# A change to a kernel

A Trainium2 kernel in Tile for eight cores. Each change is traced through the code before it is run; then its result is given, and at the end why.

## The inputs

From the reference program:

~~~python
kernel_name = 'mk_cond_resid_d1_seqx_r2_324d77'
_drawn_inputs = setup_float32
def setup_float32(seed: int=0):
    np.random.seed(seed)
    _w = jnp.asarray
    def _rec_inputs():
        import jax
        import jax.numpy as jnp
        _rk = jax.random.key(0)
        x = 7.22e-05 + 1 * jax.random.normal(jax.random.fold_in(_rk, 1), (16, 512, 1024), jnp.float32)
        _lenS = 512 - jax.random.randint(jax.random.fold_in(_rk, 7), (16,), 0, max(1, 512 // 4) + 1, jnp.int32)
        _lenS2 = 512 - jax.random.randint(jax.random.fold_in(_rk, 8), (16,), 0, max(1, 512 // 4) + 1, jnp.int32)
        cond_2048 = jax.random.bernoulli(jax.random.fold_in(_rk, 11), 0.5063, (16, 1024)).astype(jnp.float32)
        return (x, cond_2048)
    x, cond_2048 = _rec_inputs()
    def _L0_cond_setup():
        import jax, jax.numpy as jnp
        import numpy as np
        NH = 8
        NEG = -1e+30
        key = jax.random.key(0)
        k1, k2, k3, k4 = jax.random.split(key, 4)
        B, D, T = (4, 512, 1024)
        x = jax.random.normal(k1, (B, D, T), dtype=jnp.float32)
        mask = jax.random.randint(k2, (B, T), 0, 2).astype(jnp.float32)
        lim = float(np.sqrt(6.0 / (D + D)))
        Wq = jax.random.uniform(k3, (D, D), dtype=jnp.float32, minval=-lim, maxval=lim)
        Wo = jax.random.uniform(k4, (D, D), dtype=jnp.float32, minval=-lim, maxval=lim)
        return {'x': x, 'mask': mask, 'Wq': Wq, 'Wo': Wo}
    _L0_cond_all = _L0_cond_setup()
    _L0_cond_in = {k: v for k, v in _L0_cond_all.items() if k in ('Wq', 'Wo')}
    del _L0_cond_all
    return {'x': x, 'cond_2048': cond_2048, 'L0_cond_Wq': _L0_cond_in['Wq'], 'L0_cond_Wo': _L0_cond_in['Wo']}
def setup_float32(seed=0):
    import zlib
    import numpy as np
    out = dict(_drawn_inputs(seed))
    spreads = {}
    factors = {}
    for name, (base, spread) in spreads.items():
        noise = np.random.default_rng([zlib.crc32(name.encode()), seed]).standard_normal(out[name].shape)
        drawn = base * np.exp(spread * noise) if base else spread * noise
        out[name] = jnp.asarray(drawn.astype(out[name].dtype))
    for name, factor in factors.items():
        out[name] = (out[name] * factor).astype(out[name].dtype)
    return out
def setup_inputs():
    return {k: jnp.asarray(v).astype(jnp.bfloat16) for k, v in setup_float32(0).items()}
~~~

## The kernel

This version passes the check below.

~~~python
import numpy as np
from concourse import mybir
from concourse.libnrt import get_dma_mask_from_physical, logical_to_physical_core_id
BF = mybir.dt.bfloat16
F16 = mybir.dt.float16
F32 = mybir.dt.float32
I32 = mybir.dt.int32
U16 = mybir.dt.uint16
U32 = mybir.dt.uint32
AF = mybir.ActivationFunctionType
ALU = mybir.AluOpType
AX = mybir.AxisListType
ET = mybir.EngineType
NB = 2
H = 8
DK = 64
D = 512
T = 1024
NS = 576
NSG = 641
MCOL = NSG
UCOL = 0
SCALE = 0.125
QC = [[(0, 192), (192, 192), (384, 192)]] * 2
TC = [[(0, 304), (304, 352), (656, 368)]] * 2
TG = [[306, 354, 372]] * 2
NSW = 128
def input_shard_spec():
    return {
        "x": (("core_a", "core_b", "hbm"), None, None),
        "cond_2048": (("core_a", "core_b", "hbm"), None),
    }
def _consts():
    p = np.arange(128)
    cols = {}
    parts = []
    at = 0
    def put(name, a):
        nonlocal at
        a = np.asarray(a, dtype=np.float32)
        cols[name] = (at, at + a.shape[1])
        parts.append(a)
        at += a.shape[1]
    put("ident", np.eye(128))
    put("upper", (p[:, None] < p[None, :]))
    put("half", np.stack([np.broadcast_to(((p % 16) // 8 == h)[None, :], (128, 128)) for h in range(2)], 1).reshape(128, 256))
    put("sel", np.stack([(p[:, None] == 2 * np.arange(64)[None, :] + h) for h in range(2)], 1).reshape(128, 128))
    put("iota16", np.broadcast_to(np.arange(16)[None], (128, 16)))
    ic = np.concatenate([np.arange(36), np.arange(32, 36), [0]])
    put("iotac", np.broadcast_to(ic[None], (128, 41)))
    put("tval", p[:, None] * 8 + np.arange(8)[None])
    put("slot", np.stack([p, 128 + p, 256 + p, 384 + p, 512 + p % 64], 1))
    return np.concatenate(parts, 1).astype(np.float16), cols
def kernel(tc, ins, outs):
    nc = tc.nc
    out = outs[0]
    x_in, m_in, wq_in, wo_in = ins["x"], ins["cond_2048"], ins["L0_cond_Wq"], ins["L0_cond_Wo"]
    carr, cc_cols = _consts()
    ctab = nc.inline_tensor(carr)
    from contextlib import ExitStack
    es = ExitStack()
    with es:
        recvp = es.enter_context(tc.sbuf_pool(name="recv", bufs=1))
        cp = es.enter_context(tc.sbuf_pool(name="const", bufs=1))
        wp = es.enter_context(tc.sbuf_pool(name="work", bufs=1))
        xp = es.enter_context(tc.sbuf_pool(name="xi", bufs=5))
        bp = es.enter_context(tc.sbuf_pool(name="batch", bufs=2))
        pp = es.enter_context(tc.sbuf_pool(name="probs", bufs=4))
        ps_s = es.enter_context(tc.psum_pool(name="ps_s", bufs=2))
        ps_v = es.enter_context(tc.psum_pool(name="ps_v", bufs=2))
        ps_m = es.enter_context(tc.psum_pool(name="ps_m", bufs=2))
        NCH = NB * 6
        recv = [recvp.tile([128, 7, 2 * TC[k // 6][k // 2 % 3][1]], BF, name=f"recv{k}") for k in range(NCH - 4)]
        for k, old in ((8, 2), (9, 3), (10, 4), (11, 5)):
            recv.append(recv[old][:, :, 0:2 * TC[1][k // 2 % 3][1]])
        mk = cp.tile([128, NB, 8], BF, name="mk")
        ct = cp.tile([128, carr.shape[1]], F16, name="ct")
        xs = [wp.tile([128, 4, T], BF, name=f"x{b}") for b in range(NB)]
        wq = xp.tile([128, 4, D], BF, name="wq", tag="xi")
        wo = xp.tile([128, 4, D], BF, name="wo", tag="xi")
        with tc.manual_schedule(engines={ET.SP}):
            nc.sync.dma_start(out=mk[:], in_=m_in.rearrange("b (p j) -> p b j", j=8))
            nc.sync.dma_start(out=ct[:], in_=ctab[:, :])
            for pr in range(2):
                nc.sync.dma_start(out=xs[0][:, 2 * pr:2 * pr + 2], in_=x_in[0, 256 * pr:256 * (pr + 1), :].rearrange("(a p) t -> p a t", p=128))
                nc.sync.dma_start(out=wq[:, :, 256 * pr:256 * pr + 256], in_=wq_in.rearrange("(a p) i -> p a i", p=128)[:, :, 256 * pr:256 * pr + 256])
            for pr in range(2):
                nc.sync.dma_start(out=xs[1][:, 2 * pr:2 * pr + 2], in_=x_in[1, 256 * pr:256 * (pr + 1), :].rearrange("(a p) t -> p a t", p=128))
            nc.sync.dma_start(out=wo[:], in_=wo_in.rearrange("(a p) i -> p a i", p=128))
        def cst(name, lo=0, hi=None):
            a, b = cc_cols[name]
            return ct[:, a + lo:(b if hi is None else a + hi)]
        junk = cp.tile([128, 128], BF, name="junk")
        nc.vector.memset(junk[:].bitcast(U32), 0)
        one8 = cp.tile([128, 8], F32, name="one8")
        nc.vector.memset(one8[:], 1.0)
        onem = cp.tile([128, 128], F16, name="onem")
        nc.vector.memset(onem[:], 1.0)
        ident = cp.tile([128, 128], BF, name="ident")
        wqT = cp.tile([128, 4, D], BF, name="wqT")
        woT = cp.tile([128, 4, D], BF, name="woT")
        V = [wp.tile([128, 5, 4, 130], BF, name=f"V{b}") for b in range(NB)]
        qT = [wp.tile([128, 4, NS], BF, name=f"qT{b}") for b in range(NB)]
        oc = [wp.tile([128, 2, NS + 1, 2], BF, name=f"oc{b}") for b in range(NB)]
        def clear_pads(b):
            nc.gpsimd.memset(V[b][:, 4].rearrange("p a b -> p (a b)").bitcast(U32), 0)
        def warm(n):
            for _ in range(n):
                wt = ps_v.tile([128, 512], F32, name="wt", tag="pv")
                nc.tensor.matmul(wt[:], lhsT=junk[:, 0:128], rhs=junk[:].unsqueeze(1).to_broadcast([128, 4, 128]), start=True, stop=True)
        cs = cp.tile([128, NB, 8], F16, name="cs")
        rowtot = cp.tile([128, NB], F16, name="rowtot")
        offs = cp.tile([128, 2, NB], F32, name="offs")
        vi = cp.tile([128, NB, 8], I32, name="vi")
        ab = cp.tile([128, 2, NB, 8], I32, name="ab")
        abf = cp.tile([128, 2, NB, 8], F16, name="abf")
        tm = cp.tile([128, NB, 8], F16, name="tm")
        gidx = [cp.tile([128, 41], U16, name=f"gidx{b}") for b in range(NB)]
        uidx = [[cp.tile([128, -(-TG[b][c] // 16)], U16, name=f"uidx{b}_{c}") for c in range(3)] for b in range(NB)]
        valid = cp.tile([128, NB, 5], F32, name="valid")
        vm = cp.tile([128, NB, 8], F16, name="vm")
        def number_slots():
            for b in range(NB):
                nc.vector.tensor_tensor_scan(out=cs[:, b], data0=one8[:], data1=mk[:, b], initial=0.0, op0=ALU.mult, op1=ALU.add)
            nc.vector.tensor_copy(out=rowtot[:], in_=cs[:, :, 7])
            off = ps_m.tile([128, 2, NB], F32, name="off", tag="m")
            nc.tensor.matmul(off[:, 0], lhsT=cst("upper"), rhs=rowtot[:], start=True, stop=True)
            nc.tensor.matmul(off[:, 1], lhsT=onem[:], rhs=rowtot[:], start=True, stop=True)
            nc.vector.tensor_tensor(out=tm[:], in0=mk[:], in1=cst("tval").unsqueeze(1).to_broadcast([128, NB, 8]), op=ALU.mult)
            nc.vector.tensor_copy(out=ident[:], in_=cst("ident"))
            nc.vector.tensor_copy(out=offs[:], in_=off[:])
            nc.vector.scalar_tensor_tensor(out=vi[:], in0=cs[:], scalar=-1.0, in1=offs[:, 0].unsqueeze(2).to_broadcast([128, NB, 8]), op0=ALU.add, op1=ALU.add)
            nc.vector.tensor_scalar(out=ab[:, 0], in0=vi[:], scalar1=4, scalar2=None, op0=ALU.arith_shift_right)
            nc.vector.tensor_scalar(out=ab[:, 1], in0=vi[:], scalar1=15, scalar2=None, op0=ALU.bitwise_and)
            nc.vector.tensor_copy(out=abf[:], in_=ab[:])
        bmr = [cp.tile([128, 8, 8, 16], F16, name=f"bmr{b}") for b in range(NB)]
        am = [cp.tile([128, 8, 41], F16, name=f"am{b}") for b in range(NB)]
        um = [cp.tile([128, 2, 128], F16, name=f"um{b}") for b in range(NB)]
        def gather_digits(b):
            bm = cp.tile([128, 8, 16], F16, name=f"bm{b}")
            nc.vector.tensor_tensor(out=bm[:], in0=cst("iota16").unsqueeze(1).to_broadcast([128, 8, 16]), in1=abf[:, 1, b].unsqueeze(2).to_broadcast([128, 8, 16]), op=ALU.is_equal)
            nc.vector.tensor_tensor(out=am[b][:], in0=cst("iotac").unsqueeze(1).to_broadcast([128, 8, 41]), in1=abf[:, 0, b].unsqueeze(2).to_broadcast([128, 8, 41]), op=ALU.is_equal)
            nc.vector.tensor_tensor(out=bm[:], in0=bm[:], in1=tm[:, b].unsqueeze(2).to_broadcast([128, 8, 16]), op=ALU.mult)
            nc.vector.tensor_copy(out=bmr[b][:], in_=bm[:].unsqueeze(2).to_broadcast([128, 8, 8, 16]))
        def gather_index_sum(b, gp):
            for j in range(8):
                nc.tensor.matmul(gp, lhsT=bmr[b][:, j].rearrange("p a c -> p (a c)"), rhs=am[b][:, j], start=j == 0, stop=j == 7)
        def output_digits(b):
            nc.vector.scalar_tensor_tensor(out=vm[:, b], in0=vi[:, b], scalar=1.0, in1=mk[:, b], op0=ALU.add, op1=ALU.mult)
            for h in range(2):
                nc.vector.tensor_tensor(out=um[b][:, h].rearrange("p (a j) -> p a j", j=8), in0=vm[:, b].unsqueeze(1).to_broadcast([128, 16, 8]), in1=cst("half", 128 * h, 128 * h + 128).rearrange("p (a j) -> p a j", j=8), op=ALU.mult)
        def gather_index_store(b, gp):
            nc.vector.tensor_copy(out=gidx[b][:], in_=gp)
        def output_index_sum(b, up):
            for h in range(2):
                nc.tensor.matmul(up, lhsT=um[b][:, h], rhs=cst("sel", 64 * h, 64 * h + 64), start=h == 0, stop=h == 1)
        def output_index_store(b, up):
            for c in range(3):
                w = uidx[b][c].shape[1]
                lo = TC[b][c][0] // 16
                top = float(QC[b][c][0] + QC[b][c][1])
                m = min(w, 64 - lo)
                if m < w:
                    nc.vector.memset(uidx[b][c][:], 0)
                nc.vector.tensor_scalar_min(out=uidx[b][c][:, 0:m], in0=up[:, lo:lo + m], scalar1=top)
        def transpose_weight(src, dst, its, acts):
            for it in its:
                tp = ps_m.tile([128, D], BF, name="tp", tag="m")
                for ot in range(4):
                    nc.tensor.transpose(tp[:, 128 * ot:128 * (ot + 1)], src[:, ot, 128 * it:128 * (it + 1)], ident[:])
                if it in acts:
                    nc.scalar.copy(out=dst[:, it], in_=tp[:])
                else:
                    nc.vector.tensor_copy(out=dst[:, it], in_=tp[:])
        xc = [None] * NB
        xsum = [cp.tile([128, 4], F32, name=f"xsum{b}") for b in range(NB)]
        xi = {}
        def interleave(b, dt, act):
            pr, e = dt // 2, dt % 2
            if e == 0:
                xi[b, pr] = xp.tile([128, T, 2], BF, name="xi", tag="xi")
            if act:
                nc.scalar.activation(out=xi[b, pr][:, :, e], in_=xs[b][:, dt], func=AF.Copy, accum_out=xsum[b][:, dt:dt + 1])
            else:
                nc.vector.tensor_scalar(out=xi[b, pr][:, :, e], in0=xs[b][:, dt], scalar1=1.0, scalar2=None, op0=ALU.mult, op1=ALU.add, accum_out=xsum[b][:, dt:dt + 1])
        def gather_x_slot(b):
            xc[b] = bp.tile([128, 2, NSG + 1, 2], BF, name="xc")
        def gather_x(b, pr):
            nc.gpsimd.indirect_copy(
                out=xc[b][:, pr, 0:NSG, :].bitcast(U32).rearrange("p a b -> p (a b)"),
                data=xi[b, pr][:].bitcast(U32).rearrange("p a b -> p (a b)"),
                idxs=gidx[b][:, 0:41], i_know_this_is_slow=True)
        def mark_valid(b):
            nc.vector.tensor_scalar(out=valid[:, b], in0=cst("slot"), scalar1=offs[:, 1, b:b + 1], scalar2=None, op0=ALU.is_lt)
        def valid_columns(b):
            nc.gpsimd.tensor_copy(out=V[b][:, 0:4, :, 0:130:129], in_=valid[:, b, 0:4].unsqueeze(2).unsqueeze(3).to_broadcast([128, 4, 4, 2]))
            for e in range(2):
                r = slice(64 * e, 64 * e + 64)
                nc.gpsimd.tensor_copy(out=V[b][r, 4, :, 129 * e:129 * e + 1], in_=valid[r, b, 4:5].unsqueeze(1).to_broadcast([64, 4, 1]))
        def vproj(b, vp, st, dts):
            for dt in dts:
                nc.tensor.matmul(vp, lhsT=xc[b][:, dt // 2, 128 * st:128 * (st + 1), dt % 2], rhs=wqT[:, dt], start=dt == 0, stop=dt == 3)
        def vstore(b, vp, st, act):
            v3 = vp.rearrange("p (h d) -> p h d", h=4)
            vld = valid[:, b, st:st + 1]
            if st < 4:
                if act:
                    nc.scalar.activation(out=V[b][:, st, :, 1:129], in_=v3, func=AF.Copy, scale=vld)
                else:
                    nc.vector.tensor_scalar(out=V[b][:, st, :, 1:129], in0=v3, scalar1=vld, scalar2=None, op0=ALU.mult)
            else:
                for e in range(2):
                    r = slice(64 * e, 64 * e + 64)
                    nc.vector.tensor_scalar(out=V[b][r, st, :, 1 + 64 * e:65 + 64 * e], in0=v3[r, :, 64 * e:64 * e + 64], scalar1=vld[r], scalar2=None, op0=ALU.mult)
        def transpose_q(b, hp, act):
            tp = (ps_v if act and hp < 2 else ps_m).tile([128, 640], BF, name="tq", tag="pv" if act and hp < 2 else "m")
            for st in range(5):
                nc.tensor.transpose(tp[:, 128 * st:128 * (st + 1)], V[b][:, st, hp, 1:129], ident[:])
            if act and hp % 2 == 0:
                nc.scalar.copy(out=qT[b][:, hp, 0:512], in_=tp[:, 0:512])
            else:
                nc.vector.tensor_copy(out=qT[b][:, hp, 0:512], in_=tp[:, 0:512])
            nc.vector.tensor_copy(out=qT[b][0:64, hp, 512:576], in_=tp[0:64, 512:576])
            nc.vector.tensor_copy(out=qT[b][64:128, hp, 512:576], in_=tp[64:128, 576:640])
        def mean_column(b):
            for pr in range(2):
                nc.vector.tensor_scalar_mul(out=xc[b][:, pr, MCOL, :], in0=xsum[b][:, 2 * pr:2 * pr + 2], scalar1=1.0 / T)
        def uniform_sum(b, qm):
            for mt in range(4):
                for dt in range(4):
                    nc.tensor.matmul(qm[:, mt:mt + 1], lhsT=wqT[:, dt, 128 * mt:128 * (mt + 1)], rhs=xc[b][:, dt // 2, MCOL, dt % 2:dt % 2 + 1], start=dt == 0, stop=dt == 3)
        def uniform_rows(b, qm):
            qms = bp.tile([128, 4], BF, name="qms")
            nc.vector.tensor_copy(out=qms[:], in_=qm)
            return qms
        def uniform_out(b, qms):
            om = ps_m.tile([128, 8], F32, name="om", tag="m")
            for mt in range(4):
                for hp in range(4):
                    nc.tensor.matmul(om[:, mt:mt + 1], lhsT=woT[:, hp, 128 * mt:128 * (mt + 1)], rhs=qms[:, hp:hp + 1], start=hp == 0, stop=hp == 3)
            nc.vector.tensor_copy(out=oc[b][:, :, UCOL, :], in_=om[:, 0:4].rearrange("p (a e) -> p a e", e=2))
        class Chunk:
            def __init__(s, b, c):
                s.b, s.c = b, c
                s.q0, s.qn = QC[b][c]
                s.nt = -(-s.qn // 128)
                s.w = s.qn // s.nt
                s.kpt = min(4, 512 // s.qn)
                s.P = {}
                s.g = {}
                s.ctxT = None
            def units(s):
                u = [(s, hp, k0) for hp in range(4) for k0 in range(0, 4, s.kpt)]
                u.insert(2 if (s.b, s.c) == (0, 0) else 0, (s, -1, 0))
                return u
        def fill(u):
            s, hp, k0 = u
            b, q0, qn = s.b, s.q0, s.qn
            sp = ps_s.tile([128, 2, 512], F32, name="s", tag="s")
            if hp < 0:
                for h, e in ((0, 0), (2, 1), (1, 0), (3, 1), (2, 0), (0, 1), (3, 0), (1, 1)):
                    r = slice(64 * e, 64 * e + 64)
                    nc.tensor.matmul(sp[r, h // 2, (h % 2) * qn:(h % 2 + 1) * qn], lhsT=qT[b][r, h, 512:576], rhs=qT[b][r, h, q0:q0 + qn], start=True, stop=True)
                P = pp.tile([128, 4, qn], BF, name="P4", bufs=2)
                nc.scalar.activation(out=P[:].rearrange("p (a b) q -> p a (b q)", a=2), in_=sp[:, :, 0:2 * qn], func=AF.Exp, scale=SCALE)
                s.P4 = P
            else:
                for kt in range(s.kpt):
                    for e in range(2):
                        r = slice(64 * e, 64 * e + 64)
                        nc.tensor.matmul(sp[:, e, kt * qn:(kt + 1) * qn], lhsT=qT[b][r, hp, 128 * (k0 + kt):128 * (k0 + kt + 1)], rhs=qT[b][r, hp, q0:q0 + qn], start=True, stop=True)
                P = pp.tile([128, 2, s.kpt, qn], BF, name="P", tag="P")
                nc.scalar.activation(out=P[:].rearrange("p e k q -> p e (k q)"), in_=sp[:, :, 0:s.kpt * qn], func=AF.Exp, scale=SCALE)
                s.P[hp, k0] = P
        def pv(s, hp):
            b = s.b
            o2 = ps_v.tile([128, 2, 130], F32, name="pv", tag="pv")
            s.cn = getattr(s, "cn", {})
            cn = s.cn[hp] = bp.tile([128, 2, 2, DK], BF, name="cn")
            rc = bp.tile([128, 2, 2], F32, name="rc")
            nt, w = s.nt, s.w
            for ti in range(nt):
                o = ti * w
                for e in range(2):
                    for kt in range(5):
                        src = s.P[hp, kt // s.kpt * s.kpt][:, e, kt % s.kpt, o:o + w] if kt < 4 else s.P4[:, hp, o:o + w]
                        nc.tensor.matmul(o2[0:w, ti, 65 * e:65 * e + 65], lhsT=src, rhs=V[b][:, kt, hp, 65 * e:65 * e + 65], start=kt == 0, stop=kt == 4)
            nc.vector.reciprocal(rc[0:w, 0:nt], o2[0:w, 0:nt, 0:130:129])
            nc.vector.tensor_tensor(out=cn[0:w, 0:nt], in0=o2[0:w, 0:nt, 1:129].rearrange("p t (e d) -> p t e d", e=2), in1=rc[0:w, 0:nt].unsqueeze(3).to_broadcast([w, nt, 2, DK]), op=ALU.mult)
        def tail(s, hp):
            if s.ctxT is None:
                s.ctxT = bp.tile([128, 4, s.qn], BF, name="ctxT", tag=f"ctxT")
            tp = ps_m.tile([128, s.qn], BF, name="tc", tag="m")
            w = s.w
            for ti in range(s.nt):
                nc.tensor.transpose(tp[:, ti * w:ti * w + w], s.cn[hp][0:w, ti].rearrange("p e d -> p (e d)"), ident[0:w, 0:w])
            nc.vector.tensor_copy(out=s.ctxT[:, hp], in_=tp[:])
        def wo_proj(s, pr):
            b, c, q0, qn = s.b, s.c, s.q0, s.qn
            t0, tw = TC[b][c]
            op = ps_m.tile([128, 2, qn], F32, name="op", tag="m")
            for e in range(2):
                for hp in range(4):
                    nc.tensor.matmul(op[:, e], lhsT=woT[:, hp, 256 * pr + 128 * e:256 * pr + 128 * e + 128], rhs=s.ctxT[:, hp], start=hp == 0, stop=hp == 3)
            nc.vector.tensor_copy(out=oc[b][:, pr, 1 + q0:1 + q0 + qn, :].rearrange("p q e -> p e q"), in_=op[:])
            g = bp.tile([128, TG[b][c], 2], BF, name=f"g{b}{c}", tag="g", bufs=2)
            nc.gpsimd.indirect_copy(
                out=g[:].bitcast(U32).rearrange("p a b -> p (a b)"),
                data=oc[b][:, pr, 0:1 + q0 + qn].bitcast(U32).rearrange("p a b -> p (a b)"),
                idxs=uidx[b][c][:], i_know_this_is_slow=True)
            s.g[pr] = g
        def finish(s, pr):
            b, c = s.b, s.c
            t0, tw = TC[b][c]
            y = bp.tile([128, 2, tw], BF, name=f"y{b}{c}", tag="y", bufs=3)
            nc.vector.tensor_tensor(out=y[:], in0=xs[b][:, 2 * pr:2 * pr + 2, t0:t0 + tw], in1=s.g[pr][:, 0:tw, :].rearrange("p t e -> p e t"), op=ALU.add)
            ship((s.b * 3 + s.c) * 2 + pr, s.b, s.c, pr, y)
        def out_view(core, b, c, pr):
            t0, tw = TC[b][c]
            return out[core * NB + b].rearrange("(a p) t -> p a t", p=128)[:, 2 * pr:2 * pr + 2, t0:t0 + tw]
        link = [None, None]
        links = es.enter_context(ExitStack())
        def open_link(n, ks):
            links.close()
            link[0] = links.enter_context(tc.collective(replica_groups=[list(range(8))], shared_outs=[recv[k][:] for k in ks], sems=len(ks), stream=f"s{n}"))
            link[1] = ks[0]
        def ship(k, b, c, pr, y):
            yf = y[:].rearrange("p a t -> p (a t)")
            if k in (8, 10):
                open_link(k, (k, k + 1))
            cc, sem = link[0], link[0].sems[k - link[1]]
            for arm in tc.SwitchCoreId([ET.Pool, ET.SP], n=NSW):
                me = arm.logical % 8
                root = logical_to_physical_core_id(arm.logical - me, arm.node_id_4)
                if me == 0:
                    cc.wait_entry_barrier(synchronizes=[])
                    tot = 0
                    for r in range(1, 8):
                        ph = logical_to_physical_core_id(arm.logical + r, arm.node_id_4)
                        tot += bin(get_dma_mask_from_physical(ph, root)).count("1")
                    nc.sync.dma_start(out=out_view(0, b, c, pr), in_=y[:])
                    cc.wait_inc(sem, tot, acquire=[recv[k][:]])
                    for r in range(1, 8):
                        nc.sync.dma_start(out=out_view(r, b, c, pr), in_=recv[k][:, r - 1].rearrange("p (a t) -> p a t", a=2))
                else:
                    mask = get_dma_mask_from_physical(int(arm) % 128, root)
                    cc.remote_dma(recv[k][:, me - 1], yf, remote_sem=sem, pid=root % 8, routing_id=arm.pa.rid, dma_engine_mask=mask)
        with tc.manual_schedule(engines={ET.PE, ET.DVE, ET.Activation, ET.Pool}):
            clear_pads(0)
            open_link(0, range(8))
            warm(6)
            number_slots()
            warm(8)
            gather_digits(0)
            gp = ps_m.tile([128, 41], F32, name="gp", tag="m")
            gather_index_sum(0, gp[:])
            gather_index_store(0, gp[:])
            for b in range(NB):
                mark_valid(b)
            interleave(0, 0, True)
            interleave(0, 1, True)
            gather_x_slot(0)
            gather_x(0, 0)
            warm(2)
            transpose_weight(wq, wqT, (0, 1), (1,))
            interleave(0, 2, True)
            interleave(0, 3, False)
            gather_x(0, 1)
            valid_columns(0)
            clear_pads(1)
            valid_columns(1)
            warm(3)
            transpose_weight(wq, wqT, (2, 3), (3,))
            va = [ps_s.tile([128, 2, 512], F32, name="s", tag="s") for _ in range(2)]
            v4 = ps_m.tile([128, D], F32, name="vp", tag="m")
            vps = [va[st // 2][:, st % 2] for st in range(4)] + [v4[:]]
            for st in range(5):
                vproj(0, vps[st], st, (0, 1))
            gather_digits(1)
            for b in range(NB):
                output_digits(b)
            mean_column(0)
            for dt in range(4):
                interleave(1, dt, dt % 2 == 0)
            gather_x_slot(1)
            mean_column(1)
            for st in range(5):
                vproj(0, vps[st], st, (2, 3))
            misc = ps_m.tile([128, 256], F32, name="misc", tag="m")
            gp, ups, qm0 = misc[:, 0:41], [misc[:, 64 + 64 * b:128 + 64 * b] for b in range(NB)], misc[:, 192:196]
            gather_index_sum(1, gp)
            for b in range(NB):
                output_index_sum(b, ups[b])
            uniform_sum(0, qm0)
            for st in range(5):
                vstore(0, vps[st], st, st in (0, 2, 3))
            gather_index_store(1, gp)
            for b in range(NB):
                output_index_store(b, ups[b])
            qms0 = uniform_rows(0, qm0)
            for pr in range(2):
                gather_x(1, pr)
            warm(2)
            chunks = [Chunk(b, c) for b in range(NB) for c in range(3)]
            units = [u for s in chunks for u in s.units()]
            qm = {}
            def vpiece(st):
                vp = ps_m.tile([128, D], F32, name="vp", tag="m")
                vproj(1, vp[:], st, range(4))
                vstore(1, vp[:], st, False)
            extra = {}
            def place(i, f):
                extra.setdefault(i, []).append(f)
            for hp in range(4):
                transpose_q(0, hp, True)
            fill(units[0])
            place(0, lambda: transpose_weight(wo, woT, (0, 1), ()))
            place(1, lambda: transpose_weight(wo, woT, (2, 3), ()))
            place(3, lambda: uniform_out(0, qms0))
            for st in range(5):
                place(8 + 2 * st, lambda st=st: vpiece(st))
            for hp in range(4):
                place(18 + 2 * hp, lambda hp=hp: transpose_q(1, hp, False))
            def uniform1():
                qp = ps_m.tile([128, 8], F32, name="qp", tag="m")
                uniform_sum(1, qp[:, 0:4])
                qm[1] = uniform_rows(1, qp[:, 0:4])
            place(21, uniform1)
            place(23, lambda: uniform_out(1, qm[1]))
            later, after = {}, {}
            done = set()
            for i, (s, hp, k0) in enumerate(units):
                if 0 < i + 1 < len(units):
                    fill(units[i + 1])
                for f in extra.pop(i, []):
                    f()
                for f in after.pop(i, []):
                    f()
                for f in later.pop(i, []):
                    f()
                if hp >= 0 and k0 + s.kpt >= 4:
                    ok = max(i, units.index((s, -1, 0)))
                    after.setdefault(ok + 1, []).append(lambda s=s, h=hp: pv(s, h))
                    later.setdefault(ok + 3, []).append(lambda s=s, h=hp: tail(s, h))
                    if hp == 3:
                        later.setdefault(ok + 4, []).append(lambda s=s: wo_proj(s, 0))
                        later.setdefault(ok + 4, []).append(lambda s=s: wo_proj(s, 1))
                        later.setdefault(ok + 5, []).append(lambda s=s: finish(s, 0))
                        later.setdefault(ok + 6, []).append(lambda s=s: finish(s, 1))
            for i in sorted(after):
                for f in after[i]:
                    f()
            for i in sorted(later):
                for f in later[i]:
                    f()
~~~

## The check

Each version is built for the chip and then run in the instruction-level simulator with its race detector on. The run must end, and the outputs must be finite and agree with the reference within bounds. A version can fail by a data race, a semaphore race, a deadlock, NaN or inf, wrong values, a read of memory that it has not written, or a refusal by the build. The simulator fills memory that was never written with NaN and refuses most reads of bytes that still belong to an earlier tile. Tile gives a tile its slot at its first write; tiles of one tag take their slots in the order in which the code first writes them, while other ready work may be reordered; a deadlock over slots is found when the kernel is built. The race detector takes semaphore waits and drains, with what follows from them, as order. Queue order serves between TensorE's matmuls and transposes, except in the row-tile case below; on another engine it does not order a compute instruction's write after an earlier compute instruction's read, whatever the distance. It also counts as data races, when nothing orders them, two engines on one PSUM bank and 32-partition quadrant, reads included; two matmuls from different row tiles of one tiling mode into one bank and quadrant; and two Pool instructions in which different Q7 cores both read or both write the same 16 partitions, the cores being counted from each operand's start partition. A wait on an engine's compute instruction covers its earlier compute instructions. Most reads of SBUF or PSUM bytes last written under another tensor's name are refused, padding included.

## Change 1, to the kernel above

~~~diff
--- before.py
+++ after.py
@@ -21,9 +21,9 @@
 MCOL = NSG
 UCOL = 0
 SCALE = 0.125
-QC = [[(0, 192), (192, 192), (384, 192)]] * 2
-TC = [[(0, 304), (304, 352), (656, 368)]] * 2
-TG = [[306, 354, 372]] * 2
+QC = [[(0, 128), (128, 192), (320, 256)], [(0, 192), (192, 256), (448, 128)]]
+TC = [[(0, 192), (192, 336), (528, 496)], [(0, 304), (304, 464), (768, 256)]]
+TG = [[192, 336, 498], [306, 468, 258]]
 NSW = 128
 def input_shard_spec():
     return {
@@ -71,7 +71,7 @@
         ps_m = es.enter_context(tc.psum_pool(name="ps_m", bufs=2))
         NCH = NB * 6
         recv = [recvp.tile([128, 7, 2 * TC[k // 6][k // 2 % 3][1]], BF, name=f"recv{k}") for k in range(NCH - 4)]
-        for k, old in ((8, 2), (9, 3), (10, 4), (11, 5)):
+        for k, old in ((8, 4), (9, 5), (10, 2), (11, 3)):
             recv.append(recv[old][:, :, 0:2 * TC[1][k // 2 % 3][1]])
         mk = cp.tile([128, NB, 8], BF, name="mk")
         ct = cp.tile([128, carr.shape[1]], F16, name="ct")
@@ -244,7 +244,7 @@
                 s.b, s.c = b, c
                 s.q0, s.qn = QC[b][c]
                 s.nt = -(-s.qn // 128)
-                s.w = s.qn // s.nt
+                s.at = [ti * (s.qn - 128) for ti in range(s.nt)]
                 s.kpt = min(4, 512 // s.qn)
                 s.P = {}
                 s.g = {}
@@ -278,9 +278,9 @@
             s.cn = getattr(s, "cn", {})
             cn = s.cn[hp] = bp.tile([128, 2, 2, DK], BF, name="cn")
             rc = bp.tile([128, 2, 2], F32, name="rc")
-            nt, w = s.nt, s.w
+            nt, w = s.nt, 128
             for ti in range(nt):
-                o = ti * w
+                o = s.at[ti]
                 for e in range(2):
                     for kt in range(5):
                         src = s.P[hp, kt // s.kpt * s.kpt][:, e, kt % s.kpt, o:o + w] if kt < 4 else s.P4[:, hp, o:o + w]
@@ -291,9 +291,8 @@
             if s.ctxT is None:
                 s.ctxT = bp.tile([128, 4, s.qn], BF, name="ctxT", tag=f"ctxT")
             tp = ps_m.tile([128, s.qn], BF, name="tc", tag="m")
-            w = s.w
             for ti in range(s.nt):
-                nc.tensor.transpose(tp[:, ti * w:ti * w + w], s.cn[hp][0:w, ti].rearrange("p e d -> p (e d)"), ident[0:w, 0:w])
+                nc.tensor.transpose(tp[:, s.at[ti]:s.at[ti] + 128], s.cn[hp][:, ti].rearrange("p e d -> p (e d)"), ident[:])
             nc.vector.tensor_copy(out=s.ctxT[:, hp], in_=tp[:])
         def wo_proj(s, pr):
             b, c, q0, qn = s.b, s.c, s.q0, s.qn
@@ -418,15 +417,15 @@
             place(1, lambda: transpose_weight(wo, woT, (2, 3), ()))
             place(3, lambda: uniform_out(0, qms0))
             for st in range(5):
-                place(8 + 2 * st, lambda st=st: vpiece(st))
+                place(6 + 2 * st, lambda st=st: vpiece(st))
             for hp in range(4):
-                place(18 + 2 * hp, lambda hp=hp: transpose_q(1, hp, False))
+                place(16 + 2 * hp, lambda hp=hp: transpose_q(1, hp, False))
             def uniform1():
                 qp = ps_m.tile([128, 8], F32, name="qp", tag="m")
                 uniform_sum(1, qp[:, 0:4])
                 qm[1] = uniform_rows(1, qp[:, 0:4])
-            place(21, uniform1)
-            place(23, lambda: uniform_out(1, qm[1]))
+            place(17, uniform1)
+            place(21, lambda: uniform_out(1, qm[1]))
             later, after = {}, {}
             done = set()
             for i, (s, hp, k0) in enumerate(units):
~~~

### Trace

1. The diff, hunk by hunk.
 - a. `QC`, `TC`, `TG` get unequal chunks per batch. This changes shapes of `recv`, `uidx`, `g`, `y`, `P`, `P4`, `ctxT`, `op`, and the value of `kpt`.
 - b. `recv[8..11]` now alias `recv[4]`, `recv[5]`, `recv[2]`, `recv[3]`.
 - c. `Chunk.w` becomes a list `s.at` of start columns.
 - d. `pv` uses `w = 128` and `o = s.at[ti]`.
 - e. `tail` transposes 128-wide pieces at `s.at[ti]`.
 - f. `vpiece` moves to 6+2·st, `transpose_q(1, hp)` to 16+2·hp, `uniform1` to 17, `uniform_out(1)` to 21.

2. Hunk a, coverage. Batch 0 queries: 128+192+256 = 576. Batch 1: 192+256+128 = 576. Tokens: 192+336+496 = 1024 and 304+464+256 = 1024. Every `t0` (0, 192, 528, 0, 304, 768) is a multiple of 16, so `lo = TC[b][c][0] // 16` is exact: 0, 12, 33 and 0, 19, 48.

3. Index widths: ceil(TG/16) gives 12, 21, 32 and 20, 30, 17. `m = min(w, 64 - lo)` is 12, 21, 31 and 20, 30, 16. The two short cases take `memset(uidx[b][c][:], 0)` first, so no index column is unwritten. `TG` is at least `tw` in each case. Indices are held to `top`, inside `0:1 + q0 + qn`.

4. Does each chunk's token range hold more set tokens than its query end? With probability 0.5063: 192 tokens give about 97 against 128; 528 give 267 against 320; 304 give 154 against 192; 768 give 389 against 448. Each margin exceeds four standard deviations, so clipping is unlikely.

5. PSUM shapes. For qn=128, `kpt` is 4 and 4·128 = 512. For 192 it is 2 and 384. For 256 it is 2 and 512. Each `sp[:, e]` stays in one bank. The `P4` unit uses `2 * qn`, at most 512. `op` is [128, 2, 256] F32, which is 2048 bytes and one bank. Banks remain 4+2+2 = 8.

6. SBUF. `recv` columns before: 2·(608+704+736+608) = 5312; after: 2·(384+672+992+608) = 5312, so no growth. `P` goes from 1536 to 2048 bytes in four slots, `P4` from 1536 to 2048 in two; `ctxT`, `g`, `y` grow by about 1 KiB or less per tag except `y`, by about 1.5 KiB. The whole sum is near 191 KiB against about 208 KiB usable.

7. Hunk b. Chunk k=8 needs 2·464 = 928 columns and `recv[4]` has 992; k=10 needs 512 and `recv[2]` has 672. Could k=8 overwrite `recv[4]` before the root stores it? The stores of k=4 and 5 are written before `open_link(8)`, which names those bytes in `shared_outs`. They rely on earlier ships only, so no cycle appears. The internals of `tc.collective` are not printed.

8. Hunks c to e. `s.at` is [0], [0, 64] or [0, 128]. For 192 the second transpose rewrites columns 64 to 127 with the same query values, on one TensorE queue and one row tile. All 128 rows of `cn` are written by `cn[0:w, 0:nt]`, and all of `tp` is covered. Pieces start on even columns, so the 2-byte transpose pairs are aligned words, as the Trainium skill's PSUM page asks.

9. Slots in the first chunk, whose units are hp0, hp1, P4, hp2, hp3 at i=0..4. At i=3, `fill(units[4])` makes the fourth `P`, then `pv` of hp0 and hp1 frees two: four slots suffice. `cn` has two slots, but `pv` hp2 (i=4) precedes `tail` hp0 (i=5). Is that a deadlock? DVE stops at the third `cn` write. PE goes on: `pv` hp3 takes the `o2` slot freed at i=3, then the tails of hp0 and hp1 find both `m` slots free, since `om` was copied at i=3. Their transposes free `cn`, and DVE moves on. It is a stall, not a cycle. The last chunk has the same pattern of tails independent of the blocked DVE write.

10. Hunk f, unit counts. Chunk (0,0): four heads with one fill each plus P4, 5 units, i=0..4. Chunk (0,1): 8+1 = 9, i=5..13. Chunk (0,2): 9, i=14..22. Batch 1 therefore starts at `units[23]`, not at 27 as with three chunks of 9. For (1,0), `u.insert(2 if (s.b, s.c) == (0, 0) else 0, (s, -1, 0))` puts P4 first.

11. Who writes `qT[1]` before `units[23]` is filled? `place(16 + 2 * hp, ...)` gives hp0 at 16, hp1 at 18, hp2 at 20, hp3 at 22. In the loop `fill(units[i + 1])` stands before `for f in extra.pop(i, [])`. So at i=22 the code first runs `fill(units[23])`, and only afterwards `transpose_q(1, 3, False)`.

12. That fill has hp = -1 and its loop covers h = 0, 2, 1, 3. The fourth matmul is (3, 1): `lhsT=qT[b][r, h, 512:576], rhs=qT[b][r, h, q0:q0 + qn]` with b=1, h=3. The only writers of `qT[1][:, 3]` are the copies in `transpose_q(1, 3, ...)`, which come later in program order. `qT[1]` is its own tile in the `work` pool with `bufs=1`, so no earlier tile supplied those bytes. Dependency tracking sees a read followed by a write and keeps the matmul ahead of the copies. PE order is manual, which also fixes fill before those transposes. In the passing version hp3 was placed at 24 and `units[27]` was filled at i=26, so the gap was real there.

13. Remaining moved items: `vpiece` at 6..14 ends before `transpose_q` at 16. `uniform1` at 17 sets `qm[1]` before 21 uses it. `uniform_out(1)` at 21 is before batch 1's first `wo_proj`. These close.

14. Weighing. The read of `qT[1][:, 3]` before any write is certain on every schedule and on every core. It touches never-written SBUF, filled with NaN. The `cn` stall and `recv` reuse do not fail in the printed lines. The forecast is a failure by a read of memory that was never written.

Verdict before the run: it reads memory that it has not written, or goes out of bounds (chance of passing: 3 in 100).

### Result

The version read memory that it had not written, or went out of bounds.

~~~text
concourse.bass_interp.WorkerFailure: Worker process crashed during simulation: 3 (exit code 1), 5 (exit code 1), 7 (exit code 1)
Worker 3 raised RuntimeError: Attempt to read data for sbuf tensor qT1_160 (id: 29) accessed memory that's uninitialized
(The other workers' errors are in this exception's `raised`, and on stderr.)
~~~

## Trying a fix

Steps 11 and 12 found this fault. Worker 3's tensor `qT1_160` is `qT[1]`, read by `fill(units[23])` at i=22 before `transpose_q(1, 3, False)`. All four transposes must precede i=22 and follow `vpiece(4)` at 14; starting them at 15 gives 15, 17, 19, 21.

~~~diff
--- before.py
+++ after.py
@@ -420,5 +420,5 @@
                 place(6 + 2 * st, lambda st=st: vpiece(st))
             for hp in range(4):
-                place(16 + 2 * hp, lambda hp=hp: transpose_q(1, hp, False))
+                place(15 + 2 * hp, lambda hp=hp: transpose_q(1, hp, False))
             def uniform1():
                 qp = ps_m.tile([128, 8], F32, name="qp", tag="m")
~~~

Head 3 is now transposed at i=21, one iteration before `fill(units[23])`, and head 0 at 15 still follows the last `vpiece` at 14. The `m` tiles change order but not number, and each is still emptied by a DVE copy that waits on nothing written later. What remains open is what the first fault hid: the new `recv` aliases with partial widths, and the values clipped at `top`. Both look sound in the printed lines. Chance of passing: 86 in 100.

The patched version passed the check.

The pass confirms that head pair 3 now reaches `qT[1]` before the first fill of batch 1 reads it; the patched version was not run on a chip. The patch cures the fault. It gives up one trip between `vpiece(4)` and head pair 0, and hunk f otherwise stays. By the printed order, placing head pair 3 alone at 21 should also serve (not run). Hunks a to e passed only together.

The forecast's "waits on nothing written later" holds for each `m` copy's own inputs, but DVE runs in order: the copy of the first tail in chunk (0,0) stands behind a `cn` write that waits for transposes written after it.

## Why change 1 failed

The rule comes from the loop: work that a fill reads must be placed at least one trip before the trip that issues the fill. Three chunks of 9 units once put that fill at i=26, two trips after head pair 3 at 24.

A chip would be harmed too (not run): the matmuls would take leftover SBUF bytes as head pair 3's queries and its keys 512 to 575 in the P4 unit of chunk (1,0).

The trace in hindsight. The forecast before the run of change 1 was right, and by the real cause. Steps 10 to 12 decided it.

The patched version passes with hunks a to e unchanged, so it settles the doubts of steps 4, 6 and 9 for the check: the outputs agree with the reference under the new clip limits, the space fits, and the third `cn` write does not deadlock the build. Step 7's reuse of `recv[4]`, `recv[5]`, `recv[2]` and `recv[3]` rested on the unprinted inside of `tc.collective`; the pass supports it in the simulator only. The run named no second fault.

To carry over. When a change of chunk sizes alters how many units each chunk yields, recount the unit index where the next batch starts and check that every producer placed by a fixed index runs before the fill that reads it, counting the one trip by which the fill runs ahead.
